# A change to a kernel

A Trainium2 kernel in Tile for eight cores. Each change is traced through the code before it is run; then its result is given, and at the end why.

## The inputs

From the reference program:

~~~python
kernel_name = 'mk_adj_resnorm_d4_adj_r2_918bee'
~~~

The reference program's inputs, by name, type and shape, before any split over the cores:

~~~text
x: bfloat16 [32, 256, 128]
adj: bfloat16 [32, 256, 256]
L0_gnn_W_t: bfloat16 [128, 128]
L0_gnn_b_t: bfloat16 [128]
L0_gnn_W_h: bfloat16 [128, 128]
L0_gnn_theta: bfloat16 [128, 128]
L1_gnn_eps: bfloat16 [1]
L1_gnn_W1: bfloat16 [128, 256]
L1_gnn_b1: bfloat16 [256]
L1_gnn_W2: bfloat16 [256, 128]
L1_gnn_b2: bfloat16 [128]
L2_gnn_w_se: bfloat16 [3, 128]
L2_gnn_b_se: bfloat16 [3]
L2_gnn_conv1_w: bfloat16 [128, 128, 1]
L2_gnn_bn1_g: bfloat16 [128]
L2_gnn_bn1_b: bfloat16 [128]
L2_gnn_bn1_m: bfloat16 [128]
L2_gnn_bn1_v: bfloat16 [128]
L2_gnn_conv2_w: bfloat16 [128, 128, 17]
L2_gnn_bn2_g: bfloat16 [128]
L2_gnn_bn2_b: bfloat16 [128]
L2_gnn_bn2_m: bfloat16 [128]
L2_gnn_bn2_v: bfloat16 [128]
L2_gnn_w_msg: bfloat16 [128, 128]
L2_gnn_b_msg: bfloat16 [128]
L2_gnn_w_ih: bfloat16 [384, 256]
L2_gnn_b_ih: bfloat16 [384]
L2_gnn_w_hh: bfloat16 [384, 128]
L2_gnn_b_hh: bfloat16 [384]
L3_gnn_W_q: bfloat16 [128, 128]
L3_gnn_W_k: bfloat16 [128, 128]
L3_gnn_W_v: bfloat16 [128, 128]
L3_gnn_W_e: bfloat16 [8, 1]
L3_gnn_W_o: bfloat16 [128, 128]
~~~

## The kernel

This version passes the check below.

~~~python
import ml_dtypes
import numpy as np
from concourse import bass, mybir
BF = mybir.dt.bfloat16
F32 = mybir.dt.float32
ACT = mybir.ActivationFunctionType
ALU = mybir.AluOpType
AX = mybir.AxisListType
NBAT = 4
NB = 1
NG = NBAT // NB
W = NB * 256
NBLK = NB * 2
NEG = -1.0e30
def input_shard_spec():
    c = ("core_a", "core_b", "hbm")
    return {"x": (c, None, None), "adj": (c, None, None)}
def _consts():
    bf = ml_dtypes.bfloat16
    eye = np.eye(128, dtype=np.float32)
    C = eye - 1.0 / 128
    J = np.full((128, 128), 1.0 / 128, np.float32)
    I3 = 3.0 * eye
    I2 = np.zeros((128, 2, 64), np.float32)
    for k in range(128):
        I2[k, :, k % 64] = 1.0
    pm = np.zeros((128, 2), np.float32)
    for k in range(128):
        pm[k, (k // 16) % 2] = 1.0
    big = np.concatenate([eye, C, J, I3, I2.reshape(128, 128), pm], axis=1)
    return big.astype(bf)
def kernel(tc, ins, outs):
    nc = tc.nc
    out = outs[0]
    from contextlib import ExitStack
    es = ExitStack()
    with es:
        const = es.enter_context(tc.tile_pool(name="const", bufs=1))
        wk = es.enter_context(tc.tile_pool(name="wk", bufs=4))
        ps = es.enter_context(tc.tile_pool(name="ps", bufs=8, space=bass.MemoryType.PSUM))
        def ct(shape, dt, name):
            return const.tile(shape, dt, name=name, tag=name)
        def psum(name="p", dt=F32):
            n = 512 if dt == F32 else 1024
            return ps.tile([128, n], dt, name=name, tag="p")
        mm = nc.tensor.matmul
        cst = ct([128, 642], BF, "cst")
        cdram = nc.inline_tensor(_consts(), name="cst_table")
        x_sb = ct([128, NBAT, 2, 128], BF, "x_sb")
        adj_sb = ct([128, NBAT, 512], BF, "adj_sb")
        xr = ins["x"][:, :, :].rearrange("b (p q) d -> p b q d", q=2)
        ar = ins["adj"][:, :, :].rearrange("b (p q) m -> p b (q m)", q=2)
        w_h = ct([128, 128], BF, "w_h")
        w_t = ct([128, 128], BF, "w_t")
        theta = ct([128, 128], BF, "theta")
        btc = ct([128, 1], BF, "btc")
        ld = nc.sync.dma_start
        ldA = nc.scalar.dma_start
        ld(out=adj_sb[:, 0:1], in_=ar[:, 0:1])
        ldA(out=cst[:], in_=cdram[:])
        ldA(out=x_sb[:, 0:2], in_=xr[:, 0:2])
        ld(out=w_t[:], in_=ins["L0_gnn_W_t"][:, :])
        ld(out=theta[:], in_=ins["L0_gnn_theta"][:, :])
        ld(out=adj_sb[:, 1:2], in_=ar[:, 1:2])
        ld(out=w_h[:], in_=ins["L0_gnn_W_h"][:, :])
        ld(out=x_sb[:, 2:4], in_=xr[:, 2:4])
        ld(out=adj_sb[:, 2:4], in_=ar[:, 2:4])
        nc.gpsimd.dma_start(out=btc[:], in_=ins["L0_gnn_b_t"][:].rearrange("(d o) -> d o", o=1))
        VR = {}
        rows = ct([32, 128], BF, "rows")
        nc.vector.memset(rows[:], 0.0)
        order = [
            ("L1_gnn_b1", 2), ("L1_gnn_b2", 1),
            ("L2_gnn_bn1_g", 1), ("L2_gnn_bn1_b", 1), ("L2_gnn_bn1_m", 1), ("L2_gnn_bn1_v", 1),
            ("L2_gnn_bn2_g", 1), ("L2_gnn_bn2_b", 1), ("L2_gnn_bn2_m", 1), ("L2_gnn_bn2_v", 1),
            ("L2_gnn_b_ih", 3), ("L2_gnn_b_hh", 3),
        ]
        r = 0
        vec_dmas = []
        for nme, k in order:
            VR[nme] = r
            vec_dmas.append((rows[r:r + k, :], ins[nme][:].rearrange("(k d) -> k d", d=128)))
            r += k
        VR["w_se"] = r
        vec_dmas.append((rows[r:r + 3, :], ins["L2_gnn_w_se"][:, :]))
        w1 = ct([128, 256], BF, "w1")
        w2 = ct([128, 2, 128], BF, "w2")
        eps_b = ct([128, 1], BF, "eps_b")
        c1w = ct([128, 128], BF, "c1w")
        c2w = ct([128, 128, 17], BF, "c2w")
        wmsg = ct([128, 128], BF, "wmsg")
        wih = ct([128, 3, 256], BF, "wih")
        whh = ct([128, 3, 128], BF, "whh")
        wq = ct([128, 128], BF, "wq")
        wkk = ct([128, 128], BF, "wkk")
        wv = ct([128, 128], BF, "wv")
        wo = ct([128, 128], BF, "wo")
        we = ct([128, 8], BF, "we")
        bmsg = ct([128, 128], BF, "bmsg")
        nc.vector.memset(bmsg[:], 0.0)
        for o_, i_ in vec_dmas[:2]:
            ld(out=o_, in_=i_)
        ld(out=c2w[:], in_=ins["L2_gnn_conv2_w"][:, :, :])
        ld(out=w2[:], in_=ins["L1_gnn_W2"][:, :].rearrange("(k p) d -> p k d", p=128))
        ld(out=w1[:], in_=ins["L1_gnn_W1"][:, :])
        ld(out=eps_b[:], in_=ins["L1_gnn_eps"][:].rearrange("(o k) -> o k", o=1).broadcast_to([128, 1]))
        for o_, i_ in vec_dmas[2:]:
            ld(out=o_, in_=i_)
        ld(out=c1w[:], in_=ins["L2_gnn_conv1_w"][:, :, :].rearrange("o i k -> o (i k)"))
        ld(out=wmsg[:], in_=ins["L2_gnn_w_msg"][:, :])
        nc.gpsimd.dma_start(out=wih[:], in_=ins["L2_gnn_w_ih"][:, :].rearrange("(k p) d -> p k d", p=128))
        nc.gpsimd.dma_start(out=whh[:], in_=ins["L2_gnn_w_hh"][:, :].rearrange("(k p) d -> p k d", p=128))
        ld(out=bmsg[0:1, :], in_=ins["L2_gnn_b_msg"][:].rearrange("(o d) -> o d", o=1))
        ld(out=wq[:], in_=ins["L3_gnn_W_q"][:, :])
        ld(out=wkk[:], in_=ins["L3_gnn_W_k"][:, :])
        ld(out=wv[:], in_=ins["L3_gnn_W_v"][:, :])
        ld(out=wo[:], in_=ins["L3_gnn_W_o"][:, :])
        ld(out=we[:], in_=ins["L3_gnn_W_e"][:, :].rearrange("h o -> o h").broadcast_to([128, 8]))
        ident = cst[:, 0:128]
        Cc = cst[:, 128:256]
        Jm = cst[:, 256:384]
        I3 = cst[:, 384:512]
        I2 = cst[:, 512:640]
        pmb = cst[:, 640:642]
        ones = ct([128, 128], BF, "ones")
        nc.vector.memset(ones[:], 1.0)
        h1p = ct([128, NBAT, 272], BF, "h1p")
        nc.vector.memset(h1p[:, :, 0:8], 0.0)
        nc.vector.memset(h1p[:, :, 264:272], 0.0)
        BDv = ct([128, NBAT, 4, 4, 34], BF, "BDv")
        U = ct([128, NBAT * 2, 64], BF, "U")
        def fills(b):
            if b == 0:
                nc.gpsimd.memset(U[:], 0.0)
                nc.gpsimd.memset(U[:, :, 11:13], 1.0)
                nc.gpsimd.memset(U[:, :, 41:43], 1.0)
            nc.gpsimd.memset(BDv[:, b], 0.0)
            nc.gpsimd.memset(BDv[0:64, b, :, :, 16:17], 1.0)
            nc.gpsimd.memset(BDv[64:128, b, :, :, 33:34], 1.0)
        pm = ct([128, 2], F32, "pm")
        nc.vector.tensor_copy(out=pm[:], in_=pmb)
        adjT = ct([128, NBAT, 2, 256], BF, "adjT")
        mskT = ct([128, NBAT, 2, 256], BF, "mskT")
        AM = ct([128, NBAT, 2, 2, 256], BF, "AM")
        xT = ct([128, NBAT * 256], BF, "xT")
        mhalf = ct([128, NBAT * 2], F32, "mhalf")
        nc.vector.memset(mhalf[:], -0.5)
        warm = ct([128, 1], F32, "warm")
        nc.scalar.activation(out=warm[:], in_=mhalf[:, 0:1], func=ACT.Exp)
        def rsq(dst, src, eps):
            n = dst.shape[1]
            t = wk.tile([128, n], F32, name="rq", tag="rq")
            nc.vector.tensor_scalar(out=t[:], in0=src, scalar1=eps, scalar2=None, op0=ALU.add)
            nc.gpsimd.tensor_tensor(out=dst, in0=t[:], in1=mhalf[:, 0:n], op=ALU.pow)
        normn = ct([128, NBAT * 2], F32, "normn")
        xs = ct([128, NBAT * 2, 128], BF, "xs")
        def prep(g):
            b0 = g * NB
            for b in range(b0, b0 + NB):
                tp = psum("adjt", BF)
                for qm in range(2):
                    for qn in range(2):
                        o = (qm * 2 + qn) * 128
                        nc.tensor.transpose(
                            tp[:, o:o + 128],
                            adj_sb[:, b, qn * 256:(qn + 1) * 256].rearrange("p (m q) -> p q m", q=2)[:, qm, :],
                            ident)
                (nc.vector.tensor_copy if b % 2 == 0 else nc.scalar.copy)(
                    out=adjT[:, b].rearrange("p q n -> p (q n)"), in_=tp[:, 0:512])
            tp = psum("xt", BF)
            for k in range(NBLK):
                nc.tensor.transpose(tp[:, k * 128:(k + 1) * 128], x_sb[:, b0 + k // 2, k % 2, :], ident)
            nc.scalar.copy(out=xT[:, b0 * 256:b0 * 256 + W], in_=tp[:, 0:W])
            yield
            dp = psum("deg")
            for k in range(NBLK):
                for q in range(2):
                    mm(dp[:, k:k + 1], adjT[:, b0 + k // 2, q, (k % 2) * 128:(k % 2 + 1) * 128], ones[:, 0:1],
                       start=q == 0, stop=q == 1)
            rsq(normn[:, b0 * 2:b0 * 2 + NBLK], dp[:, 0:NBLK], 1e-6)
            yield
        def prep_mask():
            nc.vector.tensor_scalar(
                out=mskT[:], in0=adjT[:], scalar1=0.0, scalar2=NEG, op0=ALU.is_equal, op1=ALU.mult)
            for h in range(2):
                nc.sync.dma_start(out=AM[0:64, :, :, h, :], in_=adjT[h * 64:(h + 1) * 64])
                nc.sync.dma_start(out=AM[64:128, :, :, h, :], in_=mskT[h * 64:(h + 1) * 64])
        cols = ct([128, 32], F32, "cols")
        hb = ct([128, 8], F32, "hb")
        w_hn = ct([128, 128], BF, "w_hn")
        w2c = ct([128, 2, 128], BF, "w2c")
        I1 = ct([128, 128], BF, "I1")
        b2c = ct([128, 1], F32, "b2c")
        def prep_w0():
            nc.vector.tensor_scalar(out=hb[:, 0:1], in0=btc[:], scalar1=0.5, scalar2=None, op0=ALU.mult)
            nc.vector.tensor_scalar(out=w_hn[:], in0=w_h[:], scalar1=-1.0, scalar2=None, op0=ALU.mult)
        def col(nme, k=0):
            c = VR[nme] + k
            return cols[:, c:c + 1]
        def prep_w1():
            tp = psum("vt", BF)
            nc.tensor.transpose(tp[:, 0:32], rows[:], ident[0:32, 0:32])
            nc.vector.tensor_copy(out=cols[:], in_=tp[:, 0:32])
            sm = wk.tile([128, 2], F32, name="sm", tag="sm")
            nc.vector.tensor_reduce(out=sm[:], in_=w2[:], axis=AX.X, op=ALU.add)
            nc.vector.tensor_scalar(out=sm[:], in0=sm[:], scalar1=1.0 / 128, scalar2=None, op0=ALU.mult)
            for k in range(2):
                nc.vector.tensor_scalar(out=w2c[:, k, :], in0=w2[:, k, :], scalar1=sm[:, k:k + 1], scalar2=None, op0=ALU.subtract)
            e1 = wk.tile([128, 1], F32, name="e1", tag="e1")
            nc.vector.tensor_scalar(out=e1[:], in0=eps_b[:], scalar1=1.0, scalar2=None, op0=ALU.add)
            nc.vector.tensor_scalar(out=I1[:], in0=ident, scalar1=e1[:], scalar2=None, op0=ALU.mult)
            b2b = wk.tile([128, 1], BF, name="b2b", tag="b2b")
            nc.vector.tensor_copy(out=b2b[:], in_=col("L1_gnn_b2"))
            p = psum("b2")
            mm(p[:, 0:1], Cc, b2b[:], start=True, stop=True)
            nc.vector.tensor_copy(out=b2c[:], in_=p[:, 0:1])
        bnv = ct([128, 4], F32, "bnv")
        c1s = ct([128, 128], BF, "c1s")
        c1T = ct([128, 128], BF, "c1T")
        c2T = ct([128, 17, 128], BF, "c2T")
        wmT = ct([128, 128], BF, "wmT")
        wiT = ct([128, 2, 3, 128], BF, "wiT")
        whT = ct([128, 3, 128], BF, "whT")
        seT = ct([128, 3], BF, "seT")
        gb = ct([128, 4], F32, "gb")
        def prep_w2a():
            for i in (1, 2):
                o = (i - 1) * 2
                g_, b_, m_, v_ = (col("L2_gnn_bn%d_%s" % (i, z)) for z in "gbmv")
                rs = wk.tile([128, 1], F32, name="rs", tag="rs")
                rsq(rs[:], v_, 1e-5)
                nc.vector.tensor_tensor(out=bnv[:, o:o + 1], in0=rs[:], in1=g_, op=ALU.mult)
                t = wk.tile([128, 1], F32, name="rt", tag="rt")
                nc.vector.tensor_tensor(out=t[:], in0=m_, in1=bnv[:, o:o + 1], op=ALU.mult)
                nc.vector.tensor_tensor(out=bnv[:, o + 1:o + 2], in0=b_, in1=t[:], op=ALU.subtract)
            nc.vector.tensor_scalar(out=c1s[:], in0=c1w[:], scalar1=bnv[:, 0:1], scalar2=None, op0=ALU.mult)
            nc.vector.tensor_copy(out=seT[:], in_=cols[:, VR["w_se"]:VR["w_se"] + 3])
            bi, bh = VR["L2_gnn_b_ih"], VR["L2_gnn_b_hh"]
            t = wk.tile([128, 2], F32, name="gt", tag="gt")
            nc.vector.tensor_tensor(out=t[:], in0=cols[:, bi:bi + 2], in1=cols[:, bh:bh + 2], op=ALU.add)
            nc.vector.tensor_scalar(out=gb[:, 0:2], in0=t[:], scalar1=0.5, scalar2=None, op0=ALU.mult)
            nc.vector.tensor_copy(out=gb[:, 2:3], in_=cols[:, bi + 2:bi + 3])
            nc.vector.tensor_scalar(out=gb[:, 3:4], in0=cols[:, bh + 2:bh + 3], scalar1=0.5, scalar2=None, op0=ALU.mult)
        def tr_into(srcs, dst_flat, scale=None, eng=None):
            n = len(srcs)
            for s in range(0, n, 8):
                m = min(8, n - s)
                tp = psum("wt", BF)
                for k in range(m):
                    nc.tensor.transpose(tp[:, k * 128:(k + 1) * 128], srcs[s + k], ident)
                dst = dst_flat[:, s * 128:(s + m) * 128]
                if scale is not None:
                    nc.scalar.activation(out=dst, in_=tp[:, 0:m * 128], func=ACT.Copy, scale=scale)
                else:
                    (eng or nc.scalar.copy)(out=dst, in_=tp[:, 0:m * 128])
        def prep_w2b():
            tr_into([c1w_s[:] for c1w_s in (c1s,)], c1T[:])
            tr_into([wmsg[:]], wmT[:])
            c2f = c2T[:].rearrange("i t o -> i (t o)")
            for lo in range(0, 17, 4):
                hi = min(17, lo + 4)
                tr_into([c2w[:, :, t] for t in range(lo, hi)], c2f[:, lo * 128:hi * 128])
                yield
            for c in range(2):
                tr_into([wih[:, g, c * 128:(c + 1) * 128] for g in range(3)],
                        wiT[:, c].rearrange("i g o -> i (g o)"))
                yield
            tr_into([whh[:, g, :] for g in range(2)], whT[:, 0:2].rearrange("i g o -> i (g o)"))
            tr_into([whh[:, 2, :]], whT[:, 2], scale=0.5)
            yield
        wqT = ct([128, 128], BF, "wqT")
        wkT = ct([128, 128], BF, "wkT")
        wvT = ct([128, 128], BF, "wvT")
        woT = ct([128, 128], BF, "woT")
        WB = ct([128, 4, 128], BF, "WB")
        def prep_w3():
            tr_into([wq[:]], wqT[:], scale=0.25)
            tr_into([wkk[:]], wkT[:])
            tr_into([wv[:]], wvT[:])
            p = psum("wo")
            mm(p[:, 0:128], wo[:], Cc, start=True, stop=True)
            nc.vector.tensor_copy(out=woT[:], in_=p[:, 0:128])
            nc.gpsimd.tensor_tensor(
                out=WB[0:64].rearrange("k g (a j) -> k g a j", a=2),
                in0=I2[0:64].rearrange("k (a j) -> k a j", a=2).unsqueeze(1).broadcast_to([64, 4, 2, 64]),
                in1=we[0:64].rearrange("k (g a) -> k g a", a=2).unsqueeze(3).broadcast_to([64, 4, 2, 64]),
                op=ALU.mult)
            nc.gpsimd.tensor_copy(out=WB[64:128], in_=I2[64:128].unsqueeze(1).broadcast_to([64, 4, 128]))
        def bslice(g):
            return range(g * NB, (g + 1) * NB)
        def lnN(c_ps, dst, nm):
            ss = wt([128, NBLK], F32, "ss" + nm)
            junk = wt([128, 128], BF, "jk")
            for k in range(NBLK):
                nc.scalar.activation(out=junk[:], in_=c_ps[:, k * 128:(k + 1) * 128], func=ACT.Square,
                                     scale=float(128 ** -0.5), accum_out=ss[:, k:k + 1])
            yield
            rs = wt([128, NBLK], F32, "rsn")
            rsq(rs[:], ss[:], 1e-5)
            yield
            nc.vector.tensor_tensor(
                out=dst, in0=c_ps[:, 0:W].rearrange("p (k d) -> p k d", d=128),
                in1=rs[:].unsqueeze(2).broadcast_to([128, NBLK, 128]), op=ALU.mult)
        st = {}
        def wt(shape, dt, nm):
            return wk.tile(shape, dt, name=nm, tag=nm)
        def diag(rs):
            dg = wt([128, NBLK, 128], BF, "dg")
            for k in range(NBLK):
                nc.vector.tensor_scalar(out=dg[:, k, :], in0=ident, scalar1=rs[:, k:k + 1], scalar2=None, op0=ALU.mult)
            return dg
        def rowscale(dg):
            rb = psum("rb")
            mm(rb[:, 0:W], ones[:], dg[:].rearrange("p k n -> p (k n)"), start=True, stop=True)
            return rb
        def L0(g):
            b0 = g * NB
            gs = slice(b0 * 256, b0 * 256 + W)
            for k in range(NBLK):
                kk = b0 * 2 + k
                nc.vector.tensor_scalar(
                    out=xs[:, kk, :], in0=x_sb[:, b0 + k // 2, k % 2, :],
                    scalar1=normn[:, kk:kk + 1], scalar2=None, op0=ALU.mult)
            nrm = wt([128, W], F32, "nrm")
            dg = diag(normn[:, b0 * 2:b0 * 2 + NBLK])
            yield
            nbp = rowscale(dg)
            nc.scalar.copy(out=nrm[:], in_=nbp[:, 0:W])
            ap_ = psum("agg")
            for i, b in enumerate(bslice(g)):
                for q in range(2):
                    mm(ap_[:, i * 256:(i + 1) * 256], xs[:, b * 2 + q, :], adjT[:, b, q, :], start=q == 0, stop=q == 1)
            yield
            hs = wt([128, W], BF, "hs")
            nc.vector.tensor_tensor(out=hs[:], in0=ap_[:, 0:W], in1=nrm[:], op=ALU.mult)
            yield
            lg = psum("lg")
            mm(lg[:, 0:W], w_t[:], xT[:, gs], start=True, stop=True)
            t = wt([128, W], BF, "t0")
            nc.scalar.activation(out=t[:], in_=lg[:, 0:W], func=ACT.Tanh, scale=0.5, bias=hb[:, 0:1])
            yield
            gt = wt([128, W], BF, "g0")
            nc.vector.tensor_scalar(out=gt[:], in0=t[:], scalar1=0.5, scalar2=0.5, op0=ALU.mult, op1=ALU.add)
            yield
            het = psum("het")
            mm(het[:, 0:W], w_h[:], xT[:, gs], start=True, stop=True)
            Q = psum("Q")
            mm(Q[:, 0:W], w_hn[:], xT[:, gs], start=True, stop=False)
            mm(Q[:, 0:W], theta[:], hs[:], start=False, stop=True)
            yield
            u = wt([128, W], BF, "u0")
            nc.vector.tensor_tensor(out=u[:], in0=Q[:, 0:W], in1=gt[:], op=ALU.mult)
            yield
            o = wt([128, W], BF, "o0")
            nc.vector.tensor_tensor(out=o[:], in0=het[:, 0:W], in1=u[:], op=ALU.add)
            yield
            rl = wt([128, W], BF, "rl")
            nc.scalar.activation(out=rl[:], in_=o[:], func=ACT.Relu, scale=-1.0)
            ex = wt([128, W], BF, "ex")
            nc.scalar.activation(out=ex[:], in_=rl[:], func=ACT.Exp, scale=-1.0)
            xo = wt([128, W], BF, "xo")
            nc.gpsimd.tensor_tensor(out=xo[:], in0=xT[:, gs], in1=o[:], op=ALU.add)
            yield
            c = psum("c0")
            for k in range(NBLK):
                s = slice(k * 128, (k + 1) * 128)
                for j, tt in enumerate((xo, rl, ex)):
                    mm(c[:, s], tt[:, s], Cc, start=j == 0, stop=j == 2)
            x1 = wt([128, NBLK, 128], BF, "x1")
            yield
            yield from lnN(c, x1[:], "0")
            st["x1", g] = x1
            yield
        def lnT(c, x_out, bias, eps, nm):
            sq = wt([128, W], BF, "sq")
            nc.scalar.activation(out=sq[:], in_=c[:, 0:W], func=ACT.Square, bias=bias if bias is not None else 0.0)
            csb = wt([128, W], BF, "csb")
            if bias is None:
                nc.scalar.copy(out=csb[:], in_=c[:, 0:W])
            else:
                nc.scalar.activation(out=csb[:], in_=c[:, 0:W], func=ACT.Identity, bias=bias)
            yield
            vp = psum("var")
            for k in range(NBLK):
                mm(vp[:, k:k + 1], sq[:, k * 128:(k + 1) * 128], Jm[:, 0:1], start=True, stop=True)
            rs = wt([128, NBLK], F32, "rsT")
            yield
            rsq(rs[:], vp[:, 0:NBLK], eps)
            yield
            dg = diag(rs)
            yield
            rb = rowscale(dg)
            yield
            nc.vector.tensor_tensor(out=x_out, in0=rb[:, 0:W], in1=csb[:], op=ALU.mult)
        def L1(g):
            x1 = st["x1", g]
            hp = psum("h1")
            first = True
            for i, b in enumerate(bslice(g)):
                cs = slice(i * 256, (i + 1) * 256)
                mm(hp[:, cs], x1[:, i * 2, :], adjT[:, b, 0, :], start=first, stop=False, skip_group_check=True)
                first = False
                mm(hp[:, cs], x1[:, i * 2 + 1, :], adjT[:, b, 1, :], start=False, stop=False, skip_group_check=True)
                for q in range(2):
                    k = i * 2 + q
                    mm(hp[:, k * 128:(k + 1) * 128], x1[:, k, :], I1[:], start=False, stop=True, skip_group_check=True)
            yield
            hT = wt([128, W], BF, "hT")
            nc.scalar.copy(out=hT[:], in_=hp[:, 0:W])
            yield
            uT = wt([128, 2, W], BF, "uT")
            for k in range(2):
                up = psum("u1")
                mm(up[:, 0:W], w1[:, k * 128:(k + 1) * 128], hT[:], start=True, stop=True)
                if k == 0:
                    nc.scalar.activation(out=uT[:, k, :], in_=up[:, 0:W], func=ACT.Relu, bias=col("L1_gnn_b1", k))
                else:
                    nc.vector.tensor_scalar(out=uT[:, k, :], in0=up[:, 0:W], scalar1=col("L1_gnn_b1", k), scalar2=0.0,
                                            op0=ALU.add, op1=ALU.max)
            yield
            c = psum("c1")
            mm(c[:, 0:W], w2c[:, 0, :], uT[:, 0, :], start=True, stop=False, skip_group_check=True)
            mm(c[:, 0:W], w2c[:, 1, :], uT[:, 1, :], start=False, stop=False, skip_group_check=True)
            for k in range(NBLK):
                mm(c[:, k * 128:(k + 1) * 128], x1[:, k, :], ident, start=False, stop=True, skip_group_check=True)
            x2 = wt([128, W], BF, "x2T")
            yield from lnT(c, x2[:], b2c[:], 1e-5, "1")
            st["x2", g] = x2
            yield
        def L2(g):
            b0 = g * NB
            x2 = st["x2", g]
            p = psum("cv1")
            mm(p[:, 0:W], c1T[:], x2[:], start=True, stop=True)
            nc.scalar.activation(
                out=h1p[:, b0:b0 + NB, 8:264].rearrange("c b (p q) -> c b q p", q=2),
                in_=p[:, 0:W].rearrange("c (b q p) -> c b q p", b=NB, q=2),
                func=ACT.Relu, bias=bnv[:, 1:2])
            k0 = b0 * 2
            sp = psum("s")
            for k in range(NBLK):
                mm(sp[:, k * 3:k * 3 + 3], x2[:, k * 128:(k + 1) * 128], seT[:], start=True, stop=True)
            yield
            S = wt([128, NBLK, 3], F32, "S")
            nc.vector.tensor_copy(out=S[:], in_=sp[:, 0:NBLK * 3].rearrange("p (k c) -> p k c", c=3))
            Ug = U[:, k0:k0 + NBLK, :]
            nc.vector.tensor_copy(
                out=Ug[:, :, 32:44].rearrange("p k (r c) -> p k r c", c=6)[:, :, :, 0:3],
                in_=S[:].unsqueeze(2).broadcast_to([128, NBLK, 2, 3]))
            nc.vector.tensor_tensor(out=Ug[:, :, 35:38], in0=S[:], in1=Ug[:, :, 32:35], op=ALU.subtract)
            nc.vector.tensor_scalar(out=Ug[:, :, 0:3], in0=Ug[:, :, 32:35], scalar1=2.0, scalar2=None, op0=ALU.mult)
            nc.vector.tensor_scalar(out=Ug[:, :, 3:9], in0=Ug[:, :, 32:38],
                                    scalar1=2.0, scalar2=None, op0=ALU.mult)
            SQ = wt([128, NBLK, 3], F32, "SQ")
            nc.vector.tensor_tensor(out=SQ[:], in0=S[:], in1=S[:], op=ALU.mult)
            qn = wt([128, NBLK], F32, "qn")
            nc.vector.tensor_reduce(out=qn[:], in_=SQ[:], axis=AX.X, op=ALU.add, negate=True)
            nc.vector.tensor_copy(out=Ug[:, :, 9:10], in_=qn[:].unsqueeze(2))
            nc.vector.tensor_tensor(out=Ug[:, :, 10:11], in0=qn[:].unsqueeze(2), in1=Ug[:, :, 9:10], op=ALU.subtract)
            nc.vector.tensor_copy(out=Ug[:, :, 43:45], in_=Ug[:, :, 9:11])
            yield
            tp = psum("ut", BF)
            for k in range(NBLK):
                nc.tensor.transpose(tp[0:64, k * 128:(k + 1) * 128], Ug[:, k, :], ident)
            yield
            LT = wt([16, W], BF, "LT")
            RT = wt([16, W], BF, "RT")
            nc.vector.tensor_copy(out=LT[:], in_=tp[0:16, 0:W])
            nc.vector.tensor_copy(out=RT[:], in_=tp[32:48, 0:W])
            yield
            A = wt([128, NB, 2, 256], BF, "A")
            for i in range(NB):
                dp = psum("dist")
                for q in range(2):
                    k = i * 2 + q
                    mm(dp[:, q * 256:(q + 1) * 256], LT[:, k * 128:(k + 1) * 128], RT[:, i * 256:(i + 1) * 256],
                       start=True, stop=True)
                nc.scalar.activation(out=A[:, i].rearrange("p q n -> p (q n)"), in_=dp[:, 0:512], func=ACT.Exp)
                nc.vector.tensor_tensor(out=A[:, i], in0=A[:, i], in1=adjT[:, b0 + i], op=ALU.mult)
            yield
            mp = psum("msg")
            for k in range(NBLK):
                s = slice(k * 128, (k + 1) * 128)
                mm(mp[:, s], x2[:, s], wmT[:], start=True, stop=False)
                mm(mp[:, s], ones[:], bmsg[:], start=False, stop=True)
            yield
            msg = wt([128, NBLK, 128], BF, "msg")
            nc.vector.tensor_scalar(out=msg[:].rearrange("p k d -> p (k d)"), in0=mp[:, 0:W], scalar1=0.0, scalar2=None, op0=ALU.max)
            yield
            p = psum("cv2")
            for t in range(17):
                mm(p[:, 0:W], c2T[:, t, :], h1p[:, b0:b0 + NB, t:t + 256], start=t == 0, stop=t == 16)
            yield
            xc0 = wt([128, W], BF, "xc0")
            if True:
                for i in range(NB):
                    cs = slice(i * 256, (i + 1) * 256)
                    nc.vector.scalar_tensor_tensor(
                        out=xc0[:, cs].rearrange("c (q p) -> c q p", q=2),
                        in0=p[:, cs].rearrange("c (p q) -> c q p", q=2),
                        scalar=bnv[:, 2:3], in1=x2[:, cs].rearrange("c (q p) -> c q p", q=2),
                        op0=ALU.mult, op1=ALU.add)
            xc = wt([128, W], BF, "xc")
            nc.vector.tensor_scalar(out=xc[:], in0=xc0[:], scalar1=bnv[:, 3:4], scalar2=0.0, op0=ALU.add, op1=ALU.max)
            yield
            np_ = psum("nmp")
            for i in range(NB):
                for q in range(2):
                    mm(np_[:, i * 256:(i + 1) * 256], msg[:, i * 2 + q, :], A[:, i, q, :], start=q == 0, stop=q == 1)
            yield
            xn = wt([128, W], BF, "xn")
            nc.vector.tensor_copy(out=xn[:], in_=np_[:, 0:W])
            def gate(gi, with_h, with_i):
                p = psum("g%d" % gi)
                terms = []
                if with_h:
                    terms.append((whT[:, gi, :], x2))
                if with_i:
                    terms += [(wiT[:, 0, gi, :], xc), (wiT[:, 1, gi, :], xn)]
                for j, (w_, x_) in enumerate(terms):
                    mm(p[:, 0:W], w_, x_[:], start=j == 0, stop=j == len(terms) - 1)
                return p
            yield
            pr = gate(0, True, True)
            yield
            tr = wt([128, W], BF, "tr")
            nc.scalar.activation(out=tr[:], in_=pr[:, 0:W], func=ACT.Tanh, scale=0.5, bias=gb[:, 0:1])
            yield
            tr1 = wt([128, W], BF, "tr1")
            nc.vector.tensor_scalar(out=tr1[:], in0=tr[:], scalar1=1.0, scalar2=None, op0=ALU.add)
            yield
            ph = gate(2, True, False)
            v = wt([128, W], F32, "vv")
            nc.vector.scalar_tensor_tensor(out=v[:], in0=ph[:, 0:W], scalar=gb[:, 3:4], in1=tr1[:], op0=ALU.add, op1=ALU.mult)
            yield
            pn = gate(2, False, True)
            yield
            w_ = wt([128, W], F32, "ww")
            nc.vector.tensor_tensor(out=w_[:], in0=pn[:, 0:W], in1=v[:], op=ALU.add)
            yield
            nn = wt([128, W], BF, "nn")
            nc.scalar.activation(out=nn[:], in_=w_[:], func=ACT.Tanh, bias=gb[:, 2:3])
            yield
            pz = gate(1, True, True)
            tz = wt([128, W], BF, "tz")
            nc.scalar.activation(out=tz[:], in_=pz[:, 0:W], func=ACT.Tanh, scale=0.5, bias=gb[:, 1:2])
            yield
            d = wt([128, W], BF, "dd")
            nc.vector.tensor_tensor(out=d[:], in0=x2[:], in1=nn[:], op=ALU.subtract)
            e = wt([128, W], BF, "ee")
            nc.vector.tensor_tensor(out=e[:], in0=tz[:], in1=d[:], op=ALU.mult)
            pp = wt([128, W], BF, "pp")
            nc.vector.tensor_tensor(out=pp[:], in0=nn[:], in1=e[:], op=ALU.add)
            yield
            c = psum("c2")
            mm(c[:, 0:W], Cc, pp[:], start=True, stop=False)
            mm(c[:, 0:W], I3, x2[:], start=False, stop=True)
            x3 = wt([128, W], BF, "x3T")
            yield from lnT(c, x3[:], None, 4e-5, "2")
            st["x3", g] = x3
            yield
        def L3(g):
            b0 = g * NB
            x3 = st["x3", g]
            qp = psum("q")
            mm(qp[:, 0:W], wqT[:], x3[:], start=True, stop=True)
            yield
            qT = wt([128, W], BF, "qT")
            nc.vector.tensor_copy(out=qT[:], in_=qp[:, 0:W])
            yield
            kp = psum("k")
            mm(kp[:, 0:W], wkT[:], x3[:], start=True, stop=True)
            BDk = wt([128, NB * 4, 2, 64], BF, "BDk")
            yield
            for a in range(2):
                nc.vector.tensor_scalar(
                    out=BDk[:, :, a, :], in0=kp[:, 0:W].rearrange("p (k j) -> p k j", j=64),
                    scalar1=pm[:, a:a + 1], scalar2=None, op0=ALU.mult)
            yield
            vp = psum("v")
            for k in range(NBLK):
                s = slice(k * 128, (k + 1) * 128)
                mm(vp[:, s], x3[:, s], wvT[:], start=True, stop=True)
            for h in range(2):
                for a in range(2):
                    nc.vector.tensor_copy(
                        out=BDv[a * 64:(a + 1) * 64, b0:b0 + NB, :, :, a * 17:a * 17 + 16]
                        .rearrange("p b (q h) g d -> p h (b q) g d", h=2)[:, h],
                        in_=vp[h * 64:(h + 1) * 64, 0:W].rearrange("p (k g a d) -> p a k g d", a=2, g=4, d=16)[:, a])
            yield
            Ob = wt([128, NBLK, 128], BF, "Ob")
            for i, b in enumerate(bslice(g)):
                op_ = psum("o")
                first = True
                pend = None
                def pv(u):
                    nonlocal first
                    PT, qj = u
                    for gx in range(4):
                        for qi in range(2):
                            for h in range(2):
                                mm(op_[:, (qi * 4 + gx) * 34:(qi * 4 + gx) * 34 + 34],
                                   PT[:, gx, h, qi * 128:(qi + 1) * 128],
                                   BDv[:, b, qj * 2 + h, gx, :],
                                   start=first, stop=(qj == 1 and h == 1), skip_group_check=True)
                                first = False
                for qj in range(2):
                    S = [psum("S%d" % gx) for gx in range(4)]
                    for gx in range(4):
                        mm(S[gx][:], WB[:, gx, :], AM[:, b, qj].rearrange("p h n -> p (h n)"),
                           start=True, stop=False, skip_group_check=True)
                    for h in range(2):
                        for gx in range(4):
                            ks = slice(gx * 32, gx * 32 + 32)
                            mm(S[gx][:, h * 256:(h + 1) * 256],
                               BDk[ks, i * 4 + qj * 2 + h].rearrange("p a j -> p (a j)"),
                               qT[ks, i * 256:(i + 1) * 256],
                               start=False, stop=True, skip_group_check=True, tile_position=(gx * 32, 0))
                    PT = wt([128, 4, 2, 256], BF, "PT")
                    for gx in range(4):
                        nc.scalar.activation(out=PT[:, gx].rearrange("p h n -> p (h n)"), in_=S[gx][:], func=ACT.Exp)
                    yield
                    if pend is not None:
                        pv(pend)
                        yield
                    pend = (PT, qj)
                yield
                pv(pend)
                yield
                ov = op_[:, 0:272].rearrange("p (a d) -> p a d", d=17)
                rc = wt([128, 16, 1], F32, "rc")
                nc.vector.reciprocal(out=rc[:], in_=ov[:, :, 16:17])
                nc.vector.tensor_tensor(
                    out=Ob[:, i * 2:(i + 1) * 2, :].rearrange("p q (h d) -> p (q h) d", d=16),
                    in0=ov[:, :, 0:16], in1=rc[:].broadcast_to([128, 16, 16]), op=ALU.mult)
            yield
            tp = psum("ot", BF)
            for k in range(NBLK):
                nc.tensor.transpose(tp[:, k * 128:(k + 1) * 128], Ob[:, k, :], ident)
            yield
            OT = wt([128, W], BF, "OT")
            nc.vector.tensor_copy(out=OT[:], in_=tp[:, 0:W])
            yield
            c = psum("c3")
            for k in range(NBLK):
                s = slice(k * 128, (k + 1) * 128)
                mm(c[:, s], OT[:, s], woT[:], start=True, stop=False)
                mm(c[:, s], x3[:, s], ident, start=False, stop=True)
            yield
            yield from lnN(c, y_sb[:, b0 * 2:b0 * 2 + NBLK, :], "3")
            yield
        y_sb = ct([128, NBAT * 2, 128], BF, "y_sb")
        every = [ct([128, 8, NBLK * 128], BF, "every%d" % g) for g in range(NG)]
        orr = out[:, :, :].rearrange("(r b) (p q) d -> p r b (q d)", b=NBAT, q=2)
        link = {}
        def send(g):
            b0 = g * NB
            cc = link["cc"]
            inc = cc.remote_dma_broadcast_einops(
                every[g][:], y_sb[:, b0 * 2:b0 * 2 + NBLK, :].rearrange("p k d -> p (k d)"),
                remote_sem=cc.sems[g], repeat="R p f -> S p R f")
            cc.wait_inc(cc.sems[g], inc, acquire=[every[g][:]])
            for b in range(b0, b0 + NB):
                nc.sync.dma_start(out=orr[:, :, b, :], in_=every[g][:, :, (b - b0) * 256:(b - b0 + 1) * 256])
        def thread(g):
            yield from prep(g)
            if g == 0:
                prep_w0()
            yield from L0(g)
            fills(g)
            yield from L1(g)
            yield from L2(g)
            yield from L3(g)
            send(g)
        def weights():
            prep_w1()
            yield
            prep_w2a()
            yield
            prep_mask()
            yield
            yield from prep_w2b()
            prep_w3()
        ths = [thread(g) for g in range(NG)]
        wth = weights()
        E = mybir.EngineType
        START = (0, 2, 5, 7)
        JOINT = 26
        LAG = (0, 3, 5, 8)
        WSTART = 10
        ev = []
        for g in range(NG):
            for k in range(120):
                ev.append((k + START[g] + (0 if k < JOINT else LAG[g]), g))
        for k in range(20):
            ev.append((WSTART + k, 9))
        ev.sort()
        def run(lo, hi):
            for t, g in ev:
                if lo <= t < hi:
                    next(wth if g == 9 else ths[g], None)
        REGION = 0
        with tc.collective(replica_groups=[list(range(8))], shared_outs=[e[:] for e in every], sems=NG) as cc:
            link["cc"] = cc
            with tc.manual_schedule(engines={E.PE, E.DVE, E.Activation, E.Pool}):
                run(0, REGION)
            run(REGION, 1000)
~~~

## The check

Each version is built for the chip and then run in the instruction-level simulator with its race detector on. The run must end, and the outputs must be finite and agree with the reference within bounds. A version can fail by a data race, a semaphore race, a deadlock, NaN or inf, wrong values, a read of memory that it has not written, or a refusal by the build. The simulator fills memory that was never written with NaN and refuses most reads of bytes that still belong to an earlier tile. Tile gives a tile its slot at its first write; tiles of one tag take their slots in the order in which the code first writes them, while other ready work may be reordered; a deadlock over slots is found when the kernel is built.

## Change 1, to the kernel above

~~~diff
--- before.py
+++ after.py
@@ -684,9 +684,9 @@
         ths = [thread(g) for g in range(NG)]
         wth = weights()
         E = mybir.EngineType
-        START = (0, 2, 5, 7)
+        START = (0, 5, 10, 15)
         JOINT = 26
-        LAG = (0, 3, 5, 8)
+        LAG = (0, 0, 0, 0)
         WSTART = 10
         ev = []
         for g in range(NG):
~~~

### Trace

1. Diff hunks.
 - `START` goes from (0, 2, 5, 7) to (0, 5, 10, 15). It sets the event time at which each `thread(g)` takes its first `next`. No shape, tag or semaphore changes, only the program order in which the generators emit code.
 - `LAG` goes from (0, 3, 5, 8) to (0, 0, 0, 0). It sets the extra delay for k >= `JOINT` = 26.

2. Event times. The line is `ev.append((k + START[g] + (0 if k < JOINT else LAG[g]), g))`.
 - Thread 0: k before and k after.
 - Thread 1: k+2 then k+5 before; k+5 throughout now.
 - Thread 2: k+5 then k+10 before; k+10 throughout now.
 - Thread 3: k+7 then k+15 before; k+15 throughout now.
 From k = 26 on every thread has its old time. Only the first 26 steps of threads 1, 2 and 3 move, by 3, 5 and 8 later. The last event is 119+15 = 134, under the 1000 of `run(REGION, 1000)`. Each thread still has 120 calls, so no thread is cut short.

3. The weights generator is not moved: `ev.append((WSTART + k, 9))` with `WSTART = 10`. Its first `next` at t=10 runs `prep_w1()`, t=11 runs `prep_w2a()`, t=12 runs `prep_mask()`, and `prep_w2b` starts at t=13. At equal t, the tuple sort puts threads 0 to 3 ahead of 9.

4. Do the weights still come before their readers? Thread 0 keeps its times, so its readings of `I1`, `w2c`, `c1T` and the rest are ordered as before. Threads 1 to 3 reach those readings no earlier than before, since every shift is towards later. `hb` and `w_hn` come from `prep_w0()` in thread 0's third step at t=2, while thread 1 now starts at t=5. `fills(0)`, which clears all of `U`, stays in thread 0, ahead of the others' L2. This direction is closed by step 2's times.

5. The opposite direction: does the weights generator read anything that the threads write? `prep_w1` reads `rows`, `w2`, `eps_b`, `ident` and `Cc`, all loaded before the threads. `prep_w2a` reads `cols`, `c1w` and `bnv`, none from a thread. `prep_mask` does read thread data:
 `nc.vector.tensor_scalar(out=mskT[:], in0=adjT[:], ...)`
 and the DMAs `in_=adjT[h * 64:(h + 1) * 64]`. Both take the whole tile `[128, NBAT, 2, 256]`, all four batches.

6. Who writes `adjT`? Only `prep(g)`, before its first `yield`: `out=adjT[:, b].rearrange("p q n -> p (q n)"), in_=tp[:, 0:512]` with `NB = 1`, so b = g. That is each thread's first `next`, at t = START[g].
 - Before: batches 0, 1, 2, 3 at t = 0, 2, 5, 7, all ahead of t=12.
 - After: batch 0 at 0, batch 1 at 5, batch 2 at 10, batch 3 at 15.
 Batch 2 is still emitted ahead of t=12. Batch 3 is emitted three event times after `prep_mask`.

7. Could the dependency tracking repair this by waiting? It derives dependencies from the access history in the order in which the code emits instructions. At t=12 no write of `adjT[:, 3]` has been emitted, so no read-after-write edge to it exists. The write at t=15 comes later in that order and instead becomes a write after a read, which must wait for `prep_mask`'s reads. The order is therefore fixed the wrong way round on every schedule. It is not a race, because the later write is ordered behind the reads.

8. Does anything else fill `adjT[:, 3]`? It is a `const` tile with its own tag and bufs=1, it has no memset, and no DMA targets it. Its slot exists from the batch 0 write, so the bytes of batch 3 (2*256 bf16, 1024 bytes per partition) are allocated but never written. The VectorE read at t=12 meets the NaN fill.

9. Consequences. `is_equal` on such values does not recover the mask, and the two `AM[0:64, ...]` DMAs copy the unwritten bytes into batch 3 of `AM`. `AM` is not written again, so L3(3)'s `WB` matmul would carry NaN into the scores. That follows the bad read.

10. Slots. Four `wk` buffers serve four threads, and the stagger from k = 26 on equals the old one. The early part is spread wider, which leaves fewer threads in the same early stage at once. No new cycle is visible, though the full slot order was not run out. No semaphore line changed.

11. Weighing. The read of `adjT[:, 3]` in `prep_mask` before its only writer is certain on every schedule, and it precedes the NaN it would put in the output. The forecast is a failure by a read of never-written memory, with NaN as the nearest alternative label.

Verdict before the run: it reads memory that it has not written, or goes out of bounds (chance of passing: 3 in 100).

### Result

The version read memory that it had not written, or went out of bounds.

~~~text
concourse.bass_interp.WorkerFailure: Worker process crashed during simulation: 1 (exit code 1), 2 (exit code 1), 3 (exit code 1), 4 (exit code 1), 5 (exit code 1), 6 (exit code 1), 7 (exit code 1), 8 (exit code 1)
Worker 1 raised RuntimeError: Attempt to read data for sbuf tensor adjT_173 (id: 33) accessed memory that's partially uninitialized
(The other workers' errors are in this exception's `raised`, and on stderr.)
~~~

## Trying a fix

Step 6 found it: the message's `adjT_173` is `adjT`, partially uninitialized because `prep_mask` at t=12 precedes batch 3's writer at t=15. The repair must place `prep_mask` behind that writer, ahead of every `AM` reader. Moving `WSTART` instead would delay `I1` past thread 0's L1.

~~~diff
--- before.py
+++ after.py
@@ -678,8 +678,8 @@
             prep_w2a()
             yield
-            prep_mask()
-            yield
             yield from prep_w2b()
             prep_w3()
+            yield
+            prep_mask()
         ths = [thread(g) for g in range(NG)]
         wth = weights()
~~~

`prep_w2b` yields eight times from t=12, `prep_w3` falls at t=20 and `prep_mask` at t=21, behind all four `adjT` writes and ahead of thread 0's first `AM` read at t=55. The generator still fits its 20 calls, and `c1T` precedes its reader at t=24. No tile or semaphore is added. The remaining risk is an unexamined slot cycle from the new start times, which looks small because the early stages overlap less. Chance of passing: 93 in 100.

The patched version passed the check.

The pass confirms that `prep_mask` at t=21 follows all four writes; this is a cure, though it was not run on a chip. The mask build gives up its place ahead of the weight transposes. The cause's "Moving `WSTART` instead would delay `I1` past thread 0's L1" is false: `WSTART = 13` puts `prep_w1` at t=13, before L1 at t=15, and `prep_mask` at t=15 behind thread 3. No run tried that.

## Why change 1 failed

Tile builds dependencies from the access history in emission order, so a read has no wait for a writer emitted after it; that writer can only be held behind the read. In the kernel first printed, START[3] = 7 put the batch 3 write ahead of `prep_mask` at t=12. A chip would be harmed too: by the code, `AM` for batch 3 would be built from stale bytes and never rewritten.

The trace in hindsight. Steps 5 to 8 decided it, and they hold: a whole-tile read, and one writer per batch.

The first result settles the read of unwritten memory. Step 9's path into the scores was not run, as the simulation stopped at the read. Step 10 left the slot order unfinished, but a deadlock over slots is found when the kernel is built. The failing version was built and reached the simulator, so it had none; the patched version passed, which rules one out for the moved `prep_mask` as well.

To carry over. When start times of interleaved generators change, list each step that reads bytes which another generator writes, a read of a whole shared tile included, and check that every write it needs is still emitted before that step.
